# Start-up of the first attention batch: residual carried through PSUM, second batch's normalisation moved to GpSimd, its scores moved to another bank, fewer warm-up matmuls

A Trainium2 kernel in raw Bass, reviewed for correctness before it was run.

## The reference

~~~python
import numpy as np
import jax
import jax.numpy as jnp
def _softmax(x, axis=-1):
    return jax.nn.softmax(x, axis=axis)
def _gelu(x):
    return jax.nn.gelu(x, approximate=True)
def _silu(x):
    return jax.nn.silu(x)
def _sigmoid(x):
    return jax.nn.sigmoid(x)
def _layernorm(x, axis=-1, eps=1e-05):
    m = jnp.mean(x, axis=axis, keepdims=True)
    v = jnp.var(x, axis=axis, keepdims=True)
    return (x - m) / jnp.sqrt(v + eps)
def _scatter_add(tgt, idx, src, axis=0):
    return tgt.at[idx].add(src)
def _segment_sum(src, seg, n):
    return jax.ops.segment_sum(src, seg, n)
kernel_name = 'mk_xattn_ffn_d1_seqx_r4_f8169c'
def setup_inputs(seed: int=0):
    np.random.seed(seed)
    _w = jnp.asarray
    def _rec_inputs():
        import jax
        import jax.numpy as jnp
        _rk = jax.random.key(seed)
        x = -0.000125 + 0.9999 * jax.random.normal(jax.random.fold_in(_rk, 1), (8, 256, 256), jnp.float32)
        _lenS = 256 - jax.random.randint(jax.random.fold_in(_rk, 7), (8,), 0, max(1, 256 // 4) + 1, jnp.int32)
        _lenS2 = 120 - jax.random.randint(jax.random.fold_in(_rk, 8), (8,), 0, max(1, 120 // 4) + 1, jnp.int32)
        _ctx_1024P = jax.random.normal(jax.random.fold_in(_rk, 11), (8, 16, 256), jnp.float32)
        _ctx_1024c = jax.random.dirichlet(jax.random.fold_in(_rk, 511), 0.3 * jnp.ones((16,), jnp.float32), (8, 120))
        _ctx_1024t = jnp.einsum('bsk,bkd->bsd', _ctx_1024c, _ctx_1024P)
        _ctx_1024t = _ctx_1024t * jax.lax.rsqrt(jnp.mean(jnp.square(_ctx_1024t)) + 1e-12) * 0.953939
        ctx_1024 = -1.78809e-06 + 0.0312453 * (_ctx_1024t + 0.3 * jax.random.normal(jax.random.fold_in(_rk, 611), (8, 120, 256), jnp.float32))
        return (x, ctx_1024)
    x, ctx_1024 = _rec_inputs()
    def _L0_xattn_setup():
        import jax, jax.numpy as jnp
        import numpy as np
        E, T, H, F = (16, 512, 256, 1024)
        key = jax.random.key(seed)
        kx, k1, k2, k3 = jax.random.split(key, 4)
        s = 1.0 / np.sqrt(H)
        return {'x': jax.random.normal(kx, (E, T, H), dtype=jnp.float32), 'w1': jax.random.normal(k1, (E, F, H), dtype=jnp.float32) * s, 'v1': jax.random.normal(k2, (E, F, H), dtype=jnp.float32) * s, 'w2': jax.random.normal(k3, (E, F, H), dtype=jnp.float32) * s}
    _L0_xattn_all = _L0_xattn_setup()
    _L0_xattn_in = {k: v for k, v in _L0_xattn_all.items() if k in ()}
    del _L0_xattn_all
    def _L0_ffn_setup():
        import jax, jax.numpy as jnp
        import numpy as np
        D_IN, D_HID = (256, 1024)
        def _ternary(key, shape):
            return jax.random.randint(key, shape, -1, 2).astype(jnp.float32)
        def _tlin(x, w, s):
            return jnp.einsum('bsi,oi->bso', x, w) * s
        key = jax.random.key(seed)
        ks = jax.random.split(key, 12)
        inv = lambda fan: 1.0 / np.sqrt(fan).astype(np.float32)
        return {'x': jax.random.normal(ks[0], (4, 512, D_IN), dtype=jnp.float32), 'w1_w': _ternary(ks[1], (D_HID, D_IN)), 'w1_s': jax.random.uniform(ks[2], (D_HID,), dtype=jnp.float32) * inv(D_IN), 'w2_w': _ternary(ks[3], (D_HID, D_IN)), 'w2_s': jax.random.uniform(ks[4], (D_HID,), dtype=jnp.float32) * inv(D_IN), 'h1_w': _ternary(ks[5], (D_HID, D_HID)), 'h1_s': jax.random.uniform(ks[6], (D_HID,), dtype=jnp.float32) * inv(D_HID), 'h2_w': _ternary(ks[7], (D_HID, D_HID)), 'h2_s': jax.random.uniform(ks[8], (D_HID,), dtype=jnp.float32) * inv(D_HID), 'w3_w': _ternary(ks[9], (D_IN, D_HID)), 'w3_s': jax.random.uniform(ks[10], (D_IN,), dtype=jnp.float32) * inv(D_HID)}
    _L0_ffn_all = _L0_ffn_setup()
    _L0_ffn_in = {k: v for k, v in _L0_ffn_all.items() if k in ('w1_w', 'w1_s', 'w2_w', 'w2_s', 'h1_w', 'h1_s', 'h2_w', 'h2_s', 'w3_w', 'w3_s')}
    del _L0_ffn_all
    return {'x': x, 'ctx_1024': ctx_1024, 'L0_ffn_w1_w': _L0_ffn_in['w1_w'], 'L0_ffn_w1_s': _L0_ffn_in['w1_s'], 'L0_ffn_w2_w': _L0_ffn_in['w2_w'], 'L0_ffn_w2_s': _L0_ffn_in['w2_s'], 'L0_ffn_h1_w': _L0_ffn_in['h1_w'], 'L0_ffn_h1_s': _L0_ffn_in['h1_s'], 'L0_ffn_h2_w': _L0_ffn_in['h2_w'], 'L0_ffn_h2_s': _L0_ffn_in['h2_s'], 'L0_ffn_w3_w': _L0_ffn_in['w3_w'], 'L0_ffn_w3_s': _L0_ffn_in['w3_s']}
def reference(x, ctx_1024, L0_ffn_w1_w, L0_ffn_w1_s, L0_ffn_w2_w, L0_ffn_w2_s, L0_ffn_h1_w, L0_ffn_h1_s, L0_ffn_h2_w, L0_ffn_h2_s, L0_ffn_w3_w, L0_ffn_w3_s):
    import jax
    import jax.numpy as jnp
    def _L0_xattn_ref(x, w1, v1, w2):
        import jax, jax.numpy as jnp
        import numpy as np
        E, T, H, F = (16, 512, 256, 1024)
        x1 = jnp.einsum('eth,efh->etf', x, w1)
        x2 = jnp.einsum('eth,efh->etf', x, v1)
        h = jax.nn.gelu(x1, approximate=True) * x2
        return jnp.einsum('etf,efh->eth', h, w2)
    def _L0_ffn_ref(x, w1_w, w1_s, w2_w, w2_s, h1_w, h1_s, h2_w, h2_s, w3_w, w3_s):
        import jax, jax.numpy as jnp
        import numpy as np
        D_IN, D_HID = (256, 1024)
        def _ternary(key, shape):
            return jax.random.randint(key, shape, -1, 2).astype(jnp.float32)
        def _tlin(x, w, s):
            return jnp.einsum('bsi,oi->bso', x, w) * s
        h = jax.nn.silu(_tlin(x, w1_w, w1_s)) * _tlin(x, w2_w, w2_s)
        h = jax.nn.gelu(_tlin(h, h1_w, h1_s), approximate=False)
        h = jax.nn.gelu(_tlin(h, h2_w, h2_s), approximate=False)
        return _tlin(h, w3_w, w3_s)
    x = x + _L0_xattn_ref(_layernorm(x, axis=-1), ctx_1024, ctx_1024, ctx_1024)
    x = x + _L0_ffn_ref(_layernorm(x, axis=-1), L0_ffn_w1_w, L0_ffn_w1_s, L0_ffn_w2_w, L0_ffn_w2_s, L0_ffn_h1_w, L0_ffn_h1_s, L0_ffn_h2_w, L0_ffn_h2_s, L0_ffn_w3_w, L0_ffn_w3_s)
    return x
_drawn_inputs = setup_inputs
def setup_inputs(seed=0):
    import zlib
    import numpy as np
    out = dict(_drawn_inputs(seed))
    spreads = {}
    factors = {}
    for name, (base, spread) in spreads.items():
        noise = np.random.default_rng([zlib.crc32(name.encode()), seed]).standard_normal(out[name].shape)
        drawn = base * np.exp(spread * noise) if base else spread * noise
        out[name] = jnp.asarray(drawn.astype(out[name].dtype))
    for name, factor in factors.items():
        out[name] = (out[name] * factor).astype(out[name].dtype)
    return out
~~~

## The kernel before

This version passed the check below.

Parts that the change does not touch are left out, as marked.

~~~python
import concourse.bass as bass
from concourse import mybir
from contextlib import ExitStack
NB = 8
TB = 256
D = 256
S = 120
F = 1024
NT = 4
TT = 512
NC = 2
EPS = 1e-5
NP = 7
ORDER = {0: (0, 5, 1, 2, 3, 4, 6), 1: (0, 1, 2, 3, 4, 5, 6)}
FRESH = {0: (0, 1), 1: (0, 1, 5)}
BLOCK = {0: 0, 5: 1, 6: 3}
STORED = {2: 0, 3: 1, 4: 2, 1: 3}
FILLED = {(0, 0): 0, (0, 1): 28, (0, 2): 56, (1, 0): 72, (1, 1): 100, (1, 2): 128, (2, 0): 144}
ENTRIES = {(0, 0): 0, (0, 1): 7, (0, 2): 14, (1, 0): 15, (1, 1): 22, (1, 2): 29}
RING = 8
WRING = 3
SMALL = 1.0 / 32
GUARDS = 6
TURN = ((4, 5, 6, 7, 0, 1), (6, 7, 0, 1, 4, 5))
TURN0 = (6, 7, 0, 1, 4, 5)
FIRST = (0, 1, 4, 5)
SETS = ((6, 7, 0, 1), (2, 3, 4, 5))
SPIN = (18, 1, 1, 2)
def xattn_ffn(nc, x, ctx_tok, ctx_feat, w12, h1, h2, w3, cols, s3, out):
    f32, f32r, u16, i32 = mybir.dt.float32, mybir.dt.float32r, mybir.dt.uint16, mybir.dt.int32
    bf16, f16 = mybir.dt.bfloat16, mybir.dt.float16
    ALU, ACT = mybir.AluOpType, mybir.ActivationFunctionType
    AX = mybir.AxisListType
    ctx = ExitStack()
    with ctx:
        def sb(name, shape, dt, where=ctx):
            return where.enter_context(nc.sbuf_tensor(name, shape, dt))
        def sem(name):
            return ctx.enter_context(nc.semaphore(name))
# ... lines 40 to 44 left out
        fl = sb("fl", [128, 22 + GUARDS], f32)
        mag = sb("mag", [128, 24], f32)
        most = sb("most", [128, 3], f32)
        ft = sb("ft", [1, 2], f32)
        spare = sb("spare", [128, 2], f32)
        pad = sb("pad", [128, 256], bf16)
        early = ExitStack()
        with early:
            gw = {n: sb(f"g_{n}", sh, f32, early) for n, sh in
                  (("w1", [128, 2, F]), ("w2", [128, 2, F]), ("h1", [128, 4, 4, 512]), ("h2", [128, 4, 4, 512]),
                   ("w3", [128, 8, D]))}
            gx = sb("gx", [128, 2, D], f32, early)
            gct = sb("gct", [S, D], f32, early)
# ... lines 58 to 72 left out
        H = [sb("H0", [128, 8, 2, TT], f32), sb("H1", [128, 8, 2, TT], f32)]
        TH = sb("TH", [128, RING, TT], f16)
        TL = sb("TL", [128, RING, TT], f32r)
        WR = [sb(f"WR{i}", [128, 4 * 512], f32r) for i in range(WRING)]
        WB = [sb(f"WB{i}", [128, 4 * 512], bf16) for i in range(WRING)]
        W12 = sb("W12", [128, 2, 2, 2, 512], f32r)
        X = sb("X", [128, 2, 2, 2, TT], f32r)
        SLY = sb("SLY", [128, 4, TT], f32)
        SL, Y = SLY[:, 0:2, :], SLY[:, 2:4, :]
# ... lines 82 to 90 left out
        wS = {n: nc.dram_tensor(f"blocks_{n}", [len(STORED), 128, 4, 512], bf16, kind="Internal").ap() for n in ("h1", "h2")}
        P = [ctx.enter_context(nc.psum_tensor(f"P{i}", [128, 512], f32)) for i in range(8)]
# ... lines 93 to 101 left out
        s_S = [sem(f"s_S{i}") for i in range(4)]
        s_w = [sem(f"s_w{i}") for i in range(WRING)]
        s_wb = [sem(f"s_wb{i}") for i in range(WRING)]
        s_conv, s_th = sem("s_conv"), sem("s_th")
        s_q, s_qa, s_most, s_gd = sem("s_q"), sem("s_qa"), sem("s_most"), sem("s_gd")
        s_chk = [sem(f"s_chk{i}") for i in range(4)]
        s_id, s_one, s_mh, s_eps, s_pad = sem("s_id"), sem("s_one"), sem("s_mh"), sem("s_eps"), sem("s_pad")
        s_st = [sem("s_st1"), sem("s_st2")]
        s_mv = [sem("s_mv1"), sem("s_mv2")]
        s_rs = [sem("s_rs1"), sem("s_rs2")]
        s_xn = [sem("s_xn1"), sem("s_xn2")]
        s_tr = [sem("s_tr1"), sem("s_tr2")]
        s_xt, s_gl, s_X0 = sem("s_xt"), sem("s_gl"), sem("s_X0")
        s_s, s_o = sem("s_s"), sem("s_o")
        e_mv, e_rs, e_xn, e_tr, e_xt, e_s = (sem(f"e_{n}") for n in ("mv", "rs", "xn", "tr", "xt", "s"))
        e_gl, e_h, e_o, e_x2, e_X0 = (sem(f"e_{n}") for n in ("gl", "h", "o", "x2", "X0"))
        s_h, s_x2, s_X1 = sem("s_h"), sem("s_x2"), sem("s_X1")
        s_mm1, s_sl, s_g = sem("s_mm1"), sem("s_sl"), sem("s_g")
        s_td, s_hi, s_lo, s_tf, s_pre = sem("s_td"), sem("s_hi"), sem("s_lo"), sem("s_tf"), sem("s_pre")
        s_p, s_sn, s_cd, s_ge = sem("s_p"), sem("s_sn"), sem("s_cd"), sem("s_ge")
        s_m4, s_y, s_y2, s_out = sem("s_m4"), sem("s_y"), sem("s_y2"), sem("s_out")
        s_ab, s_fl, s_fp, s_ft = sem("s_ab"), sem("s_fl"), sem("s_fp"), sem("s_ft")
        g_w, g_in, g_out = sem("g_w"), sem("g_in"), sem("g_out")
        g_st, g_mv, g_ve, g_rs, g_xn, g_tr = (sem(f"g_{n}") for n in ("st", "mv", "ve", "rs", "xn", "tr"))
        g_xt, g_s, g_gl, g_h, g_o, g_x2 = (sem(f"g_{n}") for n in ("xt", "s", "gl", "h", "o", "x2"))
        g_m, g_sl, g_A, g_B, g_C, g_m3, g_y, g_y2 = (sem(f"g_{n}") for n in ("m", "sl", "A", "B", "C", "m3", "y", "y2"))
        x_v = x.rearrange("(b p j) d -> b p j d", j=2, p=128)
        out_v = out.rearrange("(b p j) d -> b p j d", j=2, p=128)
        def side(b):
            return P[2 + b % 2]
        def piece(j):
            return P[(2, 5)[j]]
        def half_done(eng, j, early, n, late):
            if j == 0:
                eng.wait_ge(early, n)
            else:
                eng.wait_ge(late, 1)
        def gate_no(t, m, p=1):
            return 8 * p + m if t == 0 else 8 + 8 * t + m
# ... lines 141 to 144 left out
        LOWER_FIRST = {(0, 2), (0, 4)} | {(1, p) for p in (0, 2, 4, 6)}
# ... lines 146 to 172 left out
        KEPT = {0: 0, 1: 4, 2: 8}
        ADDED = {(0, 0): 0, (0, 1): 8, (1, 0): 20, (1, 1): 28}
        TOTAL = {(0, 1): 0, (1, 1): 4, (0, 0): 8}
# ... lines 176 to 179 left out
        MADE = 1
# ... lines 181 to 187 left out
        GELU = ({(0, 0): 0, (0, 1): 4, (1, 1): 8, (1, 0): 12}, {(0, 1): 0, (1, 1): 4, (0, 0): 8, (1, 0): 12})
# ... lines 189 to 195 left out
        PLAIN = {0: (0, 0), 3: (1, 1), 5: (1, 0)}
        SUMS = {1: ((0, 1), (0, 0), (0, 0), 0), 2: ((1, 1), (0, 0), (0, 0), 4), 6: ((1, 0), (0, 0), (0, 0), 8),
# ... lines 198 to 200 left out
        PAIRS = ((0, 0), (0, 1), (1, 1), (1, 0))
# ... lines 202 to 208 left out
        TESTS = 22
        BESIDE = {(0, 0, 6): (0, 1), (0, 1, 0): (2,), (0, 1, 1): (3,), (0, 1, 2): (4,), (0, 1, 3): (5,),
# ... lines 211 to 240 left out
        def _(eng):
# ... lines 242 to 311 left out
            for j in range(4):
                eng.wait_ge(s_y2, 6 + j + 1)
                eng.dma_start(out_v[4 + j // 2, :, j % 2, :], xs[:, 8 + j, :]).then_inc(s_out, 16)
            eng.wait_ge(s_ft, 1)
            v = eng.value_load(ft[0:1, 0:1].bitcast(i32))
# ... lines 317 to 334 left out
        def _(eng):
            eng.memset(mhalf[:, :], -0.5).then_inc(s_mh, 1)
            eng.memset(ident[:, :], 0.0).then_inc(s_id, 1)
            eng.wait_ge(s_id, 1)
            eng.affine_select(out=ident[:, :], in_=ident[:, :], compare_op=ALU.not_equal, fill=1.0,
# ... lines 340 to 342 left out
            def rstd(norm, b):
                eng.wait_ge(s_mv[norm], b + 1)
                eng.tensor_tensor(rs[:, norm, b % 4, :], mv[:, norm, b % 4, :, 1], mhalf[:, :], ALU.pow).then_inc(s_rs[norm], 1)
            def rstd_half(norm, j):
                half_done(eng, j, e_mv, norm + 1, s_mv[norm])
                eng.tensor_tensor(rs[:, norm, 0, j:j + 1], mv[:, norm, 0, j, 1:2], mhalf[:, 0:1],
                                  ALU.pow).then_inc(e_rs if j == 0 else s_rs[norm], 1)
            def load_w12(i):
                eng.dma_start(W12[:, i, :, :, :], w12[:, i, :, :, :]).then_inc(s_w12[i], 16)
            def place(r):
# ... lines 353 to 383 left out
                eng.dma_start(upper_place(r), wS[("h1", "h2")[L]][STORED[s]].rearrange("p k o -> p (k o)")).then_inc(s_wb[r % WRING], 16)
                if r >= WRING:
                    reuse(eng, r - WRING)
                eng.dma_start(place(r), wS[("h1", "h2")[L]][STORED[s]].rearrange("p k o -> p (k o)")).then_inc(s_w[r % WRING], 16)
            rstd_half(0, 0)
            rstd_half(0, 1)
            for i in range(2):
                load_w12(i)
            rstd(0, 1)
            eng.wait_ge(s_rs[0], 2)
            eng.tensor_scalar(xn[0][:, 1, 0, :], xs[:, 2, :], mv[:, 0, 1, 0, 0:1], rs[:, 0, 1, 0:1],
                              ALU.subtract, ALU.mult).then_inc(e_xn, 1)
            rstd_half(1, 0)
            rstd_half(1, 1)
            rstd(1, 1)
            load_upper_block(0, h1, BLOCK[0])
            rstd(0, 2)
            load_upper_block(MADE, h1, BLOCK[5])
            load_block(0, h1, BLOCK[0])
            load_raw(0)
            rstd(0, 3)
# ... lines 405 to 441 left out
            with eng.If(v != 0):
                for b in range(NB):
                    for norm in range(2):
                        n = 2 * b + norm + 1
                        eng.wait_ge(g_mv, n)
                        eng.tensor_scalar(grs[:, :], gmv[:, :, 1], EPS, None, ALU.add).then_inc(g_ve, 1)
                        eng.wait_ge(g_ve, n)
                        eng.tensor_tensor(grs[:, :], grs[:, :], mhalf[:, :], ALU.pow).then_inc(g_rs, 1)
        @block.scalar
        def _(eng):
# ... lines 452 to 454 left out
            def table(func):
                eng.activation(spare[:, :], mhalf[:, :], func)
            def copy_t(b):
                eng.wait_ge(s_tr[0], b + 1)
                if b >= 2:
                    eng.wait_ge(s_s, b - 1)
                eng.activation(xt[:, b % 2, :, :], side(b)[:, :].rearrange("p (c t) -> p c t", c=2),
                               ACT.Copy).then_inc(s_xt, 1)
            def act_s(b):
                eng.wait_ge(s_s, b + 1)
                if b >= 2:
                    eng.wait_ge(s_h, b - 1)
                eng.activation(gl[:, b % 2, :], side(b)[0:S, 0:TB], ACT.Gelu_apprx_tanh).then_inc(s_gl, 1)
            def first(b):
                t = b // 2
                eng.wait_ge(s_tr[1], b + 1)
                if t >= 2 and b % 2 == 0:
                    eng.wait_ge(s_mm1, 16 * t)
                eng.activation(X[:, t % 2, 0, :, (b % 2) * TB:(b % 2 + 1) * TB],
                               side(b)[:, :].rearrange("p (c t) -> p c t", c=2), ACT.Copy).then_inc(s_X0, 1)
            def copy_half(j):
                half_done(eng, j, e_tr, 1, s_tr[0])
                eng.activation(xt[:, 0, :, j * 128:(j + 1) * 128], piece(j)[:, 0:TB].rearrange("p (c t) -> p c t", c=2),
                               ACT.Copy).then_inc(e_xt if j == 0 else s_xt, 1)
            def act_half(j):
                half_done(eng, j, e_s, 1, s_s)
                eng.activation(gl[:, 0, j * 128:(j + 1) * 128], piece(j)[0:S, 0:128],
                               ACT.Gelu_apprx_tanh).then_inc(e_gl if j == 0 else s_gl, 1)
            def first_half(j):
                half_done(eng, j, e_tr, 2, s_tr[1])
                eng.activation(X[:, 0, 0, :, j * 128:(j + 1) * 128], piece(j)[:, 0:TB].rearrange("p (c t) -> p c t", c=2),
                               ACT.Copy).then_inc(e_X0 if j == 0 else s_X0, 1)
            def silu(t, m, p=1):
                g = gate_no(t, m, p)
                eng.wait_ge(s_mm1, 2 * g + 1)
# ... lines 490 to 493 left out
                at = tokens1(t, p)
                eng.activation(SL[:, g % 2, at], bank1(t, 2 * m, p)[:, at], ACT.Silu, scale=sc[:, m:m + 1]).then_inc(s_sl, 1)
            def hi(c, L, s, kk):
                f = fill(c, L, s, kk)
# ... lines 498 to 501 left out
                if f >= RING:
                    eng.wait_ge(s_th, f - RING + 1)
                    eng.wait_ge(s_lo, f - RING + 1)
                eng.activation(TH[:, f % RING, :], operand(c, L, s, kk), ACT.Copy).then_inc(s_hi, 1)
            def hi4(c, half, k):
                f = fill4(c, half, k)
                gelu_done(eng, c, 1, k, half)
                eng.wait_ge(s_th, f - RING + 1)
                eng.wait_ge(s_lo, f - RING + 1)
                eng.activation(TH[:, f % RING, :], target(c, 1)[:, k, half, :], ACT.Copy, scale=SMALL).then_inc(s_hi, 1)
            def make_rounded(half):
                eng.wait_ge(s_wb[MADE], 16)
                at = slice(half * 1024, (half + 1) * 1024)
                eng.activation(WR[MADE][:, at], WB[MADE][:, at], ACT.Copy).then_inc(s_conv, 1)
            def snap(c, L, s, m):
                to = ({0: (1, 0), 1: (1, 1), 2: (0, 1)}, {0: (0, 0), 1: (1, 0), 2: (0, 1)})[L][s]
                product_done(eng, c, L, s, m)
                if (c, L, s) in ((0, 0, 1), (0, 0, 2)):
                    raw_left(eng, s + 1)
                eng.activation(tile(target(c, L), to, m), bank(c, L, s, m)[:, :], ACT.Copy).then_inc(s_sn, 1)
            def put_back(c, m):
                consumed_last(eng, 2 * c + 1, SETS[0][m])
                eng.activation(bank(c, 0, 2, m)[:, :], tile(target(c, 0), (1, 0), m), ACT.Copy).then_inc(s_pre, 1)
            def gelu(c, L, blk, m):
                col = 16 + 8 * L + 4 * blk[0] + m
# ... lines 527 to 533 left out
                else:
                    added(eng, c, L, blk, m)
                    src = to
                eng.activation(to, src, ACT.Gelu, scale=sc[:, col:col + 1]).then_inc(s_ge, 1)
            def early_products(c):
                act_s(4 * c + 2)
# ... lines 540 to 620 left out
                        magnitude(BESIDE1[t, m])
            table(ACT.Gelu_apprx_tanh)
            copy_half(0)
            copy_half(1)
            act_half(0)
            act_half(1)
            copy_t(1)
            act_s(1)
            first_half(0)
            first_half(1)
            table(ACT.Silu)
            eng.wait_ge(s_sc, 16)
            layer1(0)
            early_products(0)
            layer1(1)
            late_products(0)
            for c in range(NC):
# ... lines 638 to 663 left out
            with eng.If(v != 0):
                with eng.Fori(0, NB) as b:
                    eng.wait_ge(g_tr, 2 * b + 1)
                    eng.activation(gxt[:, :, :], P[0][:, :].rearrange("p (c t) -> p c t", c=2), ACT.Copy).then_inc(g_xt, 1)
                    eng.wait_ge(g_s, b + 1)
                    eng.activation(ggl[:, :], P[1][0:S, 0:TB], ACT.Gelu_apprx_tanh).then_inc(g_gl, 1)
                    eng.wait_ge(g_tr, 2 * b + 2)
                    eng.activation(gX[:, :, :], P[0][:, :].rearrange("p (c t) -> p c t", c=2), ACT.Copy).then_inc(g_xt, 1)
                    for m in range(8):
                        eng.wait_ge(g_m, 24 * b + m + 1)
                        eng.activation(gSL[:, :], P[3][:, 0:TB], ACT.Silu, scale=sc[:, m:m + 1]).then_inc(g_sl, 1)
                    for n, (dst, done) in enumerate(((gB, g_B), (gA, g_C))):
                        for m in range(8):
                            eng.wait_ge(g_m, 24 * b + 8 + 8 * n + m + 1)
                            col = 16 + 8 * n + m
                            eng.activation(dst[:, m, :], P[3][:, 0:TB], ACT.Gelu, scale=sc[:, col:col + 1]).then_inc(done, 1)
        @block.vector
        def _(eng):
# ... lines 682 to 684 left out
            def spread(norm, b):
                if norm == 0:
                    eng.wait_ge(s_x[b], 16)
                for j in range(2):
                    eng.bn_stats(st[:, norm, b % 4, j, 0:6], xs[:, 2 * b + j, :]).then_inc(s_st[norm], 1)
            def gather(norm, b):
                eng.wait_ge(s_st[norm], 2 * b + 2)
                for j in range(2):
                    last = eng.bn_aggr(mv[:, norm, b % 4, j, :], st[:, norm, b % 4, j, :])
                last.then_inc(s_mv[norm], 1)
            def scale(norm, b):
                if b >= 2:
                    eng.wait_ge(s_tr[norm], b - 1)
                eng.wait_ge(s_mv[norm], b + 1)
                eng.wait_ge(s_rs[norm], b + 1)
                for j in range(1 if (norm, b) == (0, 1) else 0, 2):
                    eng.tensor_scalar(xn[norm][:, b % 2, j, :], xs[:, 2 * b + j, :], mv[:, norm, b % 4, j, 0:1],
                                      rs[:, norm, b % 4, j:j + 1], ALU.subtract, ALU.mult).then_inc(s_xn[norm], 1)
            def stats_half(j):
                eng.wait_ge(s_x0[j], 16)
                eng.bn_stats(st[:, 0, 0, j, 0:6], xs[:, j, :]).then_inc(s_st[0], 1)
                eng.wait_ge(s_st[0], j + 1)
                eng.bn_aggr(mv[:, 0, 0, j, :], st[:, 0, 0, j, :]).then_inc(e_mv if j == 0 else s_mv[0], 1)
            def spread_half(j):
                half_done(eng, j, e_x2, 1, s_x2)
                eng.bn_stats(st[:, 1, 0, j, 0:6], xs[:, j, :]).then_inc(s_st[1], 1)
            def gather_half(j):
                eng.wait_ge(s_st[1], j + 1)
                eng.bn_aggr(mv[:, 1, 0, j, :], st[:, 1, 0, j, :]).then_inc(e_mv if j == 0 else s_mv[1], 1)
            def scale_half(norm, j):
                half_done(eng, j, e_mv, norm + 1, s_mv[norm])
                half_done(eng, j, e_rs, norm + 1, s_rs[norm])
                eng.tensor_scalar(xn[norm][:, 0, j, :], xs[:, j, :], mv[:, norm, 0, j, 0:1], rs[:, norm, 0, j:j + 1],
                                  ALU.subtract, ALU.mult).then_inc(s_xn[norm], 1)
            def gate_half(j):
                half_done(eng, j, e_gl, 1, s_gl)
                at = slice(j * 128, (j + 1) * 128)
                eng.tensor_tensor(hh[:, 0, at], piece(j)[0:S, 0:128], gl[:, 0, at],
                                  ALU.mult).then_inc(e_h if j == 0 else s_h, 1)
            def add_half(j):
                half_done(eng, j, e_o, 1, s_o)
                done = e_x2 if j == 0 else s_x2
                eng.tensor_tensor(xs[:, j, :], piece(j)[:, 0:D], xs[:, j, :], ALU.add).then_inc(done, 1)
            def second_half(j):
                half_done(eng, j, e_X0, 1, s_X0)
                at = slice(j * 128, (j + 1) * 128)
                last = eng.tensor_tensor(X[:, 0, 1, :, at], piece(j)[:, 0:TB].rearrange("p (c t) -> p c t", c=2),
                                         X[:, 0, 0, :, at].bitcast(f32), ALU.subtract)
                if j == 1:
                    last.then_inc(s_X1, 1)
            def gate(b):
                eng.wait_ge(s_gl, b + 1)
                if b >= 2:
                    eng.wait_ge(s_o, b - 1)
                eng.tensor_tensor(hh[:, b % 2, :], side(b)[0:S, 0:TB], gl[:, b % 2, :], ALU.mult).then_inc(s_h, 1)
            def resid(b):
                add_in(b)
                stats(1, b)
            def add_in(b):
                eng.wait_ge(s_o, b + 1)
                r = xs[:, 2 * b:2 * b + 2, :]
                eng.tensor_tensor(r, side(b)[:, :].rearrange("p (j d) -> p j d", j=2), r, ALU.add).then_inc(s_x2, 1)
                eng.wait_ge(s_x2, b + 1)
            def second(b):
                t = b // 2
                eng.wait_ge(s_X0, b + 1)
                at = slice((b % 2) * TB, (b % 2 + 1) * TB)
                eng.tensor_tensor(X[:, t % 2, 1, :, at], side(b)[:, :].rearrange("p (c t) -> p c t", c=2),
                                  X[:, t % 2, 0, :, at].bitcast(f32), ALU.subtract).then_inc(s_X1, 1)
            def both(t, m, p=1):
                g = gate_no(t, m, p)
# ... lines 756 to 760 left out
                eng.scalar_tensor_tensor(out=source(t // 2, 0)[:, m, t % 2, at], in0=bank1(t, 2 * m + 1, p)[:, at],
                                         scalar=sc[:, 8 + m:9 + m], in1=SL[:, g % 2, at],
                                         op0=ALU.mult, op1=ALU.mult).then_inc(s_g, 1)
            def add(c, L, s, kk):
                one, two, to, at = SUMS[s]
                src = source(c, L)
# ... lines 767 to 777 left out
                if s == 4:
                    eng.wait_ge(s_td, n + kk + 1)
                eng.tensor_tensor(tile(src, to, kk), tile(src, one, kk), tile(src, two, kk), ALU.subtract).then_inc(s_td, 1)
            def lo(c, L, s, kk):
                f = fill(c, L, s, kk)
# ... lines 783 to 785 left out
                eng.tensor_tensor(TL[:, f % RING, :], operand(c, L, s, kk), TH[:, f % RING, :],
                                  ALU.subtract).then_inc(s_lo, 1)
            def lo4(c, half, k):
                f = fill4(c, half, k)
                eng.wait_ge(s_hi, f + 1)
                eng.wait_ge(s_tf, f - RING + 1)
                eng.scalar_tensor_tensor(out=TL[:, f % RING, :], in0=target(c, 1)[:, k, half, :], scalar=SMALL,
                                         in1=TH[:, f % RING, :], op0=ALU.mult, op1=ALU.subtract).then_inc(s_lo, 1)
            def guard():
                eng.tensor_tensor(mag[:, 0:8], sc[:, 0:8], sc[:, 8:16], ALU.mult).then_inc(s_q, 1)
                eng.scalar_tensor_tensor(out=mag[:, 8:24], in0=sc[:, 16:32], scalar=-1.0, in1=sc[:, 16:32],
                                         op0=ALU.mult, op1=ALU.max).then_inc(s_qa, 1)
                eng.wait_ge(s_q, 1)
                eng.scalar_tensor_tensor(out=mag[:, 0:8], in0=mag[:, 0:8], scalar=-1.0, in1=mag[:, 0:8],
                                         op0=ALU.mult, op1=ALU.max).then_inc(s_qa, 1)
                eng.wait_ge(s_qa, 2)
                eng.tensor_reduce(most[:, :], mag[:, :].rearrange("p (v m) -> p v m", v=3), AX.X, ALU.max).then_inc(s_most, 1)
                eng.wait_ge(s_most, 1)
                for at, (low, high) in ((slice(0, 1), (2.0 ** -20, 2.0 ** -8)), (slice(1, 3), (2.0 ** -12, 0.06))):
                    n = TESTS + 2 * at.start
                    eng.tensor_scalar(fl[:, n:n + at.stop - at.start], most[:, at], high, None, ALU.is_gt).then_inc(s_gd, 1)
                    n = n + at.stop - at.start
                    eng.tensor_scalar(fl[:, n:n + at.stop - at.start], most[:, at], low, None, ALU.is_lt).then_inc(s_gd, 1)
            def total(c, L, blk, m):
                to = tile(target(c, L), blk, m)
# ... lines 811 to 813 left out
                kept(eng, c, L, {(0, 1): 2, (1, 1): 1, (0, 0): 0}[blk], m)
                eng.tensor_tensor(to, bank(c, L, s, m)[:, :], other, ALU.add).then_inc(s_cd, 1)
            def test(i):
                eng.wait_ge(s_ab, i + 1)
# ... lines 818 to 909 left out
            def combine(p):
                r = raw(p)
                eng.wait_ge(s_raw[p], 32)
                eng.tensor_tensor(r[:, 3, :], r[:, 2, :], r[:, 3, :], ALU.add).then_inc(s_comb, 1)
                eng.tensor_tensor(r[:, 2, :], r[:, 0, :], r[:, 2, :], ALU.subtract).then_inc(s_comb, 1)
                eng.wait_ge(s_comb, 4 * p + 1)
                eng.tensor_tensor(r[:, 0, :], r[:, 3, :], r[:, 0, :], ALU.subtract).then_inc(s_comb, 1)
                eng.wait_ge(s_comb, 4 * p + 3)
                eng.tensor_tensor(r[:, 1, :], r[:, 1, :], r[:, 0, :], ALU.subtract).then_inc(s_comb, 1)
            def last(c, half, q):
                t = 2 * c + half
# ... lines 921 to 931 left out
                eng.scalar_tensor_tensor(out=y, in0=p[:, :].rearrange("p (j d) -> p j d", j=2), scalar=1.0 / SMALL,
                                         in1=s3b[:, :].rearrange("p (j d) -> p j d", j=1).broadcast_to([128, 2, D]),
                                         op0=ALU.mult, op1=ALU.mult).then_inc(s_y, 1)
                eng.wait_ge(s_y, n + 1)
                r = xs[:, 4 * t + 2 * q:4 * t + 2 * q + 2, :]
                eng.tensor_tensor(r, y, r, ALU.add).then_inc(s_y2, 1)
            def final(j):
                eng.wait_ge(s_m4, 3 + j + 1)
                at = slice((j % 2) * D, (j % 2 + 1) * D)
                eng.scalar_tensor_tensor(out=Y[:, j // 2, at], in0=P[(SETS[0] + SETS[1])[2 + j]][:, 0:D], scalar=1.0 / SMALL,
                                         in1=s3b[:, :], op0=ALU.mult, op1=ALU.mult).then_inc(s_y, 1)
                eng.wait_ge(s_y, 6 + j + 1)
                eng.tensor_tensor(xs[:, 8 + j, :], Y[:, j // 2, at], xs[:, 8 + j, :], ALU.add).then_inc(s_y2, 1)
            def layer1(t):
                for m in range(8 if t == 0 else 0):
# ... lines 947 to 973 left out
            eng.memset(pad[:, :], 0.0).then_inc(s_pad, 1)
            eng.memset(st[:, :, :, :, 6:8], 0.0).then_inc(s_eps, 1)
            eng.memset(st[:, :, :, :, 8:9], D * EPS).then_inc(s_eps, 1)
            eng.wait_ge(s_eps, 2)
            stats_half(0)
            stats_half(1)
            scale_half(0, 0)
            scale_half(0, 1)
            spread(0, 1)
            gather(0, 1)
            gate_half(0)
            scale(0, 1)
            gate_half(1)
            add_half(0)
            spread_half(0)
            add_half(1)
            gather_half(0)
            spread_half(1)
            gather_half(1)
            scale_half(1, 0)
            scale_half(1, 1)
            gate(1)
# ... lines 996 to 1040 left out
            with eng.If(v != 0):
                with eng.Fori(0, NB) as b:
                    eng.wait_ge(g_in, 48 * (b + 1))
                    for norm in range(2):
                        n = 2 * b + norm
                        if norm:
                            eng.wait_ge(g_o, b + 1)
                            eng.tensor_tensor(gx[:, :, :], P[2][:, :].rearrange("p (j d) -> p j d", j=2), gx[:, :, :], ALU.add).then_inc(g_x2, 1)
                            eng.wait_ge(g_x2, b + 1)
                        for j in range(2):
                            eng.bn_stats(gst[:, j, :], gx[:, j, :]).then_inc(g_st, 1)
                        eng.wait_ge(g_st, 2 * n + 2)
                        eng.memset(gz[:, :], 0.0)
# ... lines 1054 to 1058 left out
                        for j in range(2):
                            eng.tensor_scalar(gxn[:, j, :], gx[:, j, :], gmv[:, j, 0:1], grs[:, j:j + 1],
                                              ALU.subtract, ALU.mult).then_inc(g_xn, 1)
                        if norm == 0:
                            eng.wait_ge(g_gl, b + 1)
                            eng.tensor_tensor(ghh[:, :], P[1][0:S, 0:TB], ggl[:, :], ALU.mult).then_inc(g_h, 1)
                    for m in range(8):
                        eng.wait_ge(g_sl, 8 * b + m + 1)
                        eng.scalar_tensor_tensor(out=gA[:, m, :], in0=P[4][:, 0:TB], scalar=sc[:, 8 + m:9 + m], in1=gSL[:, :],
                                                 op0=ALU.mult, op1=ALU.mult).then_inc(g_A, 1)
                    eng.wait_ge(g_m3, b + 1)
                    for j in range(2):
                        eng.tensor_tensor(gy[:, j, :], P[5][:, j * D:(j + 1) * D], s3b[:, :], ALU.mult).then_inc(g_y, 1)
                    eng.wait_ge(g_y, 2 * b + 2)
                    eng.tensor_tensor(gx[:, :, :], gy[:, :, :], gx[:, :, :], ALU.add).then_inc(g_y2, 1)
        @block.tensor
        def _(eng):
            def turn(norm, b):
                if norm == 0 and b >= 2:
                    eng.wait_ge(s_X1, b - 1)
                if norm == 0 and b in (4, 5):
                    gelu_done(eng, 0, 1, b, 0)
                for j in range(2):
                    if (norm, b, j) == (0, 1, 0):
                        eng.wait_ge(e_xn, 1)
                    else:
                        eng.wait_ge(s_xn[norm], 2 * b + j + (0 if norm == 0 and b >= 1 else 1))
                    for c in range(2):
                        out_ = eng.transpose(side(b)[:, c * TB + j * 128:c * TB + (j + 1) * 128],
                                             xn[norm][:, b % 2, j, c * 128:(c + 1) * 128], ident[:, :])
                out_.then_inc(s_tr[norm], 1)
            def score(b):
                eng.wait_ge(s_cf[b // 2], 16)
                eng.wait_ge(s_xt, b + 1)
                for c in range(2):
                    out_ = eng.matmul(side(b)[0:S, 0:TB], cf[:, (b // 2) % 2, b % 2, c, :], xt[:, b % 2, c, :],
                                      start=(c == 0), stop=(c == 1))
                out_.then_inc(s_s, 1)
            def weigh(b):
                eng.wait_ge(s_ct[b // 2], 16)
                eng.wait_ge(s_h, b + 1)
                for j in range(2):
                    out_ = eng.matmul(side(b)[:, j * D:(j + 1) * D], hh[:, b % 2, j * 128:(j + 1) * 128],
                                      ct[0:S, (b // 2) % 2, b % 2, :], start=True, stop=True)
                out_.then_inc(s_o, 1)
            def first_free(t, i, p=1):
                c = t // 2
# ... lines 1106 to 1237 left out
            def layer4_lower(c, half, k, js=range(4)):
# ... lines 1239 to 1243 left out
                for j in js:
# ... lines 1245 to 1248 left out
                    elif j == 3:
                        out_.then_inc(s_tf, 1)
            def spin(n):
                for _ in range(n):
                    eng.matmul(P[0][:, 0:256], pad[:, 0:128], pad[:, :], start=True, stop=True)
# ... lines 1254 to 1277 left out
            def layer1(t):
                if t == 0:
                    eng.wait_ge(s_X1, 1)
                    for i in range(16):
                        if i % 8 == 0:
                            eng.wait_ge(s_w12[i // 8], 16)
                        if i >= 6:
                            consumed(eng, 0, i - 6, 0)
                        group(0, i, 0).then_inc(s_mm1, 1)
                        if i == 9:
                            turn(1, 1)
                        if i == 12:
                            turn(0, 2)
                eng.wait_ge(s_X1, 2 * t + 2)
                for i in range(16):
                    first_free(t, i)
                    group(t, i).then_inc(s_mm1, 1)
                    attend(t, i)
            def turn_half(norm, j):
                eng.wait_ge(s_xn[norm], j + 1)
                for c in range(2):
                    out_ = eng.transpose(piece(j)[:, c * 128:(c + 1) * 128], xn[norm][:, 0, j, c * 128:(c + 1) * 128], ident[:, :])
                out_.then_inc(e_tr if j == 0 else s_tr[norm], 1)
            def score_half(j):
                eng.wait_ge(e_cf, 16)
                half_done(eng, j, e_xt, 1, s_xt)
                for c in range(2):
                    out_ = eng.matmul(piece(j)[0:S, 0:128], cf[:, 0, 0, c, :], xt[:, 0, c, j * 128:(j + 1) * 128],
                                      start=(c == 0), stop=(c == 1))
                out_.then_inc(e_s if j == 0 else s_s, 1)
            def weigh_half(j):
                eng.wait_ge(e_ct, 16)
                half_done(eng, j, e_h, 1, s_h)
                eng.matmul(piece(j)[:, 0:D], hh[:, 0, j * 128:(j + 1) * 128], ct[0:S, 0, 0, :],
                           start=True, stop=True).then_inc(e_o if j == 0 else s_o, 1)
            eng.wait_ge(s_pad, 1)
            spin(SPIN[0])
            eng.wait_ge(s_id, 2)
            turn_half(0, 0)
            turn_half(0, 1)
            score_half(0)
            score_half(1)
            spin(SPIN[1])
            weigh_half(0)
            spin(SPIN[2])
            weigh_half(1)
            spin(SPIN[3])
            turn(0, 1)
            score(1)
            turn_half(1, 0)
            turn_half(1, 1)
            weigh(1)
            for c in range(NC):
# ... lines 1331 to 1338 left out
                for half in (1, 0):
                    if (c, half) == (1, 0):
# ... lines 1341 to 1346 left out
                        eng.wait_ge(s_gd, 4)
                        eng.matmul(P[SETS[1][3]][0:1, 0:TESTS + GUARDS], ones[:, :], fl[:, :], start=True, stop=True).then_inc(s_fp, 1)
                        for j in range(4):
                            for k in range(4, 8):
# ... lines 1351 to 1365 left out
            with eng.If(v != 0):
                eng.wait_ge(g_w, 16 * 7)
                for b in range(NB):
# ... lines 1369 to 1394 left out
                    for i, (n, src, ready, done) in enumerate((("h1", gA, g_A, g_B), ("h2", gB, g_B, g_C))):
                        eng.wait_ge(ready, 8 * (b + 1))
                        for m in range(8):
                            if m:
                                eng.wait_ge(done, 8 * b + m)
                            for k in range(8):
                                blk = k // 4 + 2 * (m // 4)
# ... lines 1402 to 1410 left out
_INS = ["x", "ctx_tok", "ctx_feat", "w12", "h1", "h2", "w3", "cols", "s3"]
def kernel(x, ctx_1024, L0_ffn_w1_w, L0_ffn_w1_s, L0_ffn_w2_w, L0_ffn_w2_s, L0_ffn_h1_w, L0_ffn_h1_s,
# ... lines 1413 to 1436 left out
    for name in _INS:
        a = np.ascontiguousarray(arrays[name])
        given[f"in_{name}"] = a
        args.append(nc.dram_tensor(f"in_{name}", a.shape, mybir.dt.from_np(a.dtype), kind="ExternalInput").ap())
    args.append(nc.dram_tensor("out", (NB * TB, D), mybir.dt.float32, kind="ExternalOutput").ap())
# ... lines 1442 to 1445 left out
~~~

## The change

The change shortens the chain that leads from the first loads to the first feed-forward matmuls. The first batch's residual is put into PSUM by an identity matmul, and the attention output is accumulated onto it. VectorE can then take statistics and normalise straight from PSUM, while ScalarE copies the sum back into `xs` off the critical path. GpSimd normalises both halves of batch 1 with a negated mean, batch 1's scores go to P[0] so that they can start after the first copied chunk, and the second W12 load and some warm-up matmuls are moved or dropped.

~~~diff
--- before.py
+++ after.py
@@ -24,9 +24,9 @@
 TURN = ((4, 5, 6, 7, 0, 1), (6, 7, 0, 1, 4, 5))
 TURN0 = (6, 7, 0, 1, 4, 5)
 FIRST = (0, 1, 4, 5)
 SETS = ((6, 7, 0, 1), (2, 3, 4, 5))
-SPIN = (18, 1, 1, 2)
+SPIN = (13, 1)
 def xattn_ffn(nc, x, ctx_tok, ctx_feat, w12, h1, h2, w3, cols, s3, out):
     f32, f32r, u16, i32 = mybir.dt.float32, mybir.dt.float32r, mybir.dt.uint16, mybir.dt.int32
     bf16, f16 = mybir.dt.bfloat16, mybir.dt.float16
     ALU, ACT = mybir.AluOpType, mybir.ActivationFunctionType
@@ -47,8 +47,9 @@
         most = sb("most", [128, 3], f32)
         ft = sb("ft", [1, 2], f32)
         spare = sb("spare", [128, 2], f32)
         pad = sb("pad", [128, 256], bf16)
+        nm = sb("nm", [128, 2], f32)
         early = ExitStack()
         with early:
             gw = {n: sb(f"g_{n}", sh, f32, early) for n, sh in
                   (("w1", [128, 2, F]), ("w2", [128, 2, F]), ("h1", [128, 4, 4, 512]), ("h2", [128, 4, 4, 512]),
@@ -104,8 +105,9 @@
         s_wb = [sem(f"s_wb{i}") for i in range(WRING)]
         s_conv, s_th = sem("s_conv"), sem("s_th")
         s_q, s_qa, s_most, s_gd = sem("s_q"), sem("s_qa"), sem("s_most"), sem("s_gd")
         s_chk = [sem(f"s_chk{i}") for i in range(4)]
+        s_nm, s_keep = sem("s_nm"), [sem("s_keep0"), sem("s_keep1")]
         s_id, s_one, s_mh, s_eps, s_pad = sem("s_id"), sem("s_one"), sem("s_mh"), sem("s_eps"), sem("s_pad")
         s_st = [sem("s_st1"), sem("s_st2")]
         s_mv = [sem("s_mv1"), sem("s_mv2")]
         s_rs = [sem("s_rs1"), sem("s_rs2")]
@@ -113,9 +115,9 @@
         s_tr = [sem("s_tr1"), sem("s_tr2")]
         s_xt, s_gl, s_X0 = sem("s_xt"), sem("s_gl"), sem("s_X0")
         s_s, s_o = sem("s_s"), sem("s_o")
         e_mv, e_rs, e_xn, e_tr, e_xt, e_s = (sem(f"e_{n}") for n in ("mv", "rs", "xn", "tr", "xt", "s"))
-        e_gl, e_h, e_o, e_x2, e_X0 = (sem(f"e_{n}") for n in ("gl", "h", "o", "x2", "X0"))
+        e_gl, e_h, e_o, e_X0 = (sem(f"e_{n}") for n in ("gl", "h", "o", "X0"))
         s_h, s_x2, s_X1 = sem("s_h"), sem("s_x2"), sem("s_X1")
         s_mm1, s_sl, s_g = sem("s_mm1"), sem("s_sl"), sem("s_g")
         s_td, s_hi, s_lo, s_tf, s_pre = sem("s_td"), sem("s_hi"), sem("s_lo"), sem("s_tf"), sem("s_pre")
         s_p, s_sn, s_cd, s_ge = sem("s_p"), sem("s_sn"), sem("s_cd"), sem("s_ge")
@@ -128,10 +130,14 @@
         x_v = x.rearrange("(b p j) d -> b p j d", j=2, p=128)
         out_v = out.rearrange("(b p j) d -> b p j d", j=2, p=128)
         def side(b):
             return P[2 + b % 2]
+        def scored(b):
+            return (P[0] if b == 1 else side(b))[0:S, 0:TB]
         def piece(j):
             return P[(2, 5)[j]]
+        def carried(j):
+            return P[(1, 4)[j]][:, 0:D]
         def half_done(eng, j, early, n, late):
             if j == 0:
                 eng.wait_ge(early, n)
             else:
@@ -386,16 +392,18 @@
                     reuse(eng, r - WRING)
                 eng.dma_start(place(r), wS[("h1", "h2")[L]][STORED[s]].rearrange("p k o -> p (k o)")).then_inc(s_w[r % WRING], 16)
             rstd_half(0, 0)
             rstd_half(0, 1)
-            for i in range(2):
-                load_w12(i)
+            load_w12(0)
             rstd(0, 1)
             eng.wait_ge(s_rs[0], 2)
-            eng.tensor_scalar(xn[0][:, 1, 0, :], xs[:, 2, :], mv[:, 0, 1, 0, 0:1], rs[:, 0, 1, 0:1],
-                              ALU.subtract, ALU.mult).then_inc(e_xn, 1)
+            eng.wait_ge(s_nm, 1)
+            for j in range(2):
+                eng.tensor_scalar(xn[0][:, 1, j, :], xs[:, 2 + j, :], nm[:, j:j + 1], rs[:, 0, 1, j:j + 1],
+                                  ALU.add, ALU.mult).then_inc(e_xn, 1)
             rstd_half(1, 0)
             rstd_half(1, 1)
+            load_w12(1)
             rstd(1, 1)
             load_upper_block(0, h1, BLOCK[0])
             rstd(0, 2)
             load_upper_block(MADE, h1, BLOCK[5])
@@ -463,9 +471,9 @@
             def act_s(b):
                 eng.wait_ge(s_s, b + 1)
                 if b >= 2:
                     eng.wait_ge(s_h, b - 1)
-                eng.activation(gl[:, b % 2, :], side(b)[0:S, 0:TB], ACT.Gelu_apprx_tanh).then_inc(s_gl, 1)
+                eng.activation(gl[:, b % 2, :], scored(b), ACT.Gelu_apprx_tanh).then_inc(s_gl, 1)
             def first(b):
                 t = b // 2
                 eng.wait_ge(s_tr[1], b + 1)
                 if t >= 2 and b % 2 == 0:
@@ -479,8 +487,15 @@
             def act_half(j):
                 half_done(eng, j, e_s, 1, s_s)
                 eng.activation(gl[:, 0, j * 128:(j + 1) * 128], piece(j)[0:S, 0:128],
                                ACT.Gelu_apprx_tanh).then_inc(e_gl if j == 0 else s_gl, 1)
+            def copy_t_by_chunk():
+                eng.wait_ge(s_tr[0], 2)
+                for c in range(2):
+                    eng.activation(xt[:, 1, c, :], side(1)[:, c * TB:(c + 1) * TB], ACT.Copy).then_inc((e_xt, s_xt)[c], 1)
+            def keep_half(j):
+                eng.wait_ge(s_xn[1], j + 1)
+                eng.activation(xs[:, j, :], carried(j), ACT.Copy).then_inc(s_keep[j], 1)
             def first_half(j):
                 half_done(eng, j, e_tr, 2, s_tr[1])
                 eng.activation(X[:, 0, 0, :, j * 128:(j + 1) * 128], piece(j)[:, 0:TB].rearrange("p (c t) -> p c t", c=2),
                                ACT.Copy).then_inc(e_X0 if j == 0 else s_X0, 1)
@@ -623,12 +638,14 @@
             copy_half(0)
             copy_half(1)
             act_half(0)
             act_half(1)
-            copy_t(1)
+            copy_t_by_chunk()
+            keep_half(0)
             act_s(1)
             first_half(0)
             first_half(1)
+            keep_half(1)
             table(ACT.Silu)
             eng.wait_ge(s_sc, 16)
             layer1(0)
             early_products(0)
@@ -696,36 +713,32 @@
                 if b >= 2:
                     eng.wait_ge(s_tr[norm], b - 1)
                 eng.wait_ge(s_mv[norm], b + 1)
                 eng.wait_ge(s_rs[norm], b + 1)
-                for j in range(1 if (norm, b) == (0, 1) else 0, 2):
+                for j in range(2):
                     eng.tensor_scalar(xn[norm][:, b % 2, j, :], xs[:, 2 * b + j, :], mv[:, norm, b % 4, j, 0:1],
                                       rs[:, norm, b % 4, j:j + 1], ALU.subtract, ALU.mult).then_inc(s_xn[norm], 1)
             def stats_half(j):
                 eng.wait_ge(s_x0[j], 16)
                 eng.bn_stats(st[:, 0, 0, j, 0:6], xs[:, j, :]).then_inc(s_st[0], 1)
                 eng.wait_ge(s_st[0], j + 1)
                 eng.bn_aggr(mv[:, 0, 0, j, :], st[:, 0, 0, j, :]).then_inc(e_mv if j == 0 else s_mv[0], 1)
             def spread_half(j):
-                half_done(eng, j, e_x2, 1, s_x2)
-                eng.bn_stats(st[:, 1, 0, j, 0:6], xs[:, j, :]).then_inc(s_st[1], 1)
+                half_done(eng, j, e_o, 1, s_o)
+                eng.bn_stats(st[:, 1, 0, j, 0:6], carried(j)).then_inc(s_st[1], 1)
             def gather_half(j):
                 eng.wait_ge(s_st[1], j + 1)
                 eng.bn_aggr(mv[:, 1, 0, j, :], st[:, 1, 0, j, :]).then_inc(e_mv if j == 0 else s_mv[1], 1)
             def scale_half(norm, j):
                 half_done(eng, j, e_mv, norm + 1, s_mv[norm])
                 half_done(eng, j, e_rs, norm + 1, s_rs[norm])
-                eng.tensor_scalar(xn[norm][:, 0, j, :], xs[:, j, :], mv[:, norm, 0, j, 0:1], rs[:, norm, 0, j:j + 1],
+                eng.tensor_scalar(xn[norm][:, 0, j, :], carried(j) if norm else xs[:, j, :], mv[:, norm, 0, j, 0:1], rs[:, norm, 0, j:j + 1],
                                   ALU.subtract, ALU.mult).then_inc(s_xn[norm], 1)
             def gate_half(j):
                 half_done(eng, j, e_gl, 1, s_gl)
                 at = slice(j * 128, (j + 1) * 128)
                 eng.tensor_tensor(hh[:, 0, at], piece(j)[0:S, 0:128], gl[:, 0, at],
                                   ALU.mult).then_inc(e_h if j == 0 else s_h, 1)
-            def add_half(j):
-                half_done(eng, j, e_o, 1, s_o)
-                done = e_x2 if j == 0 else s_x2
-                eng.tensor_tensor(xs[:, j, :], piece(j)[:, 0:D], xs[:, j, :], ALU.add).then_inc(done, 1)
             def second_half(j):
                 half_done(eng, j, e_X0, 1, s_X0)
                 at = slice(j * 128, (j + 1) * 128)
                 last = eng.tensor_tensor(X[:, 0, 1, :, at], piece(j)[:, 0:TB].rearrange("p (c t) -> p c t", c=2),
@@ -735,17 +748,17 @@
             def gate(b):
                 eng.wait_ge(s_gl, b + 1)
                 if b >= 2:
                     eng.wait_ge(s_o, b - 1)
-                eng.tensor_tensor(hh[:, b % 2, :], side(b)[0:S, 0:TB], gl[:, b % 2, :], ALU.mult).then_inc(s_h, 1)
+                eng.tensor_tensor(hh[:, b % 2, :], scored(b), gl[:, b % 2, :], ALU.mult).then_inc(s_h, 1)
             def resid(b):
                 add_in(b)
                 stats(1, b)
             def add_in(b):
                 eng.wait_ge(s_o, b + 1)
                 r = xs[:, 2 * b:2 * b + 2, :]
                 eng.tensor_tensor(r, side(b)[:, :].rearrange("p (j d) -> p j d", j=2), r, ALU.add).then_inc(s_x2, 1)
-                eng.wait_ge(s_x2, b + 1)
+                eng.wait_ge(s_x2, b)
             def second(b):
                 t = b // 2
                 eng.wait_ge(s_X0, b + 1)
                 at = slice((b % 2) * TB, (b % 2 + 1) * TB)
@@ -980,14 +993,13 @@
             scale_half(0, 0)
             scale_half(0, 1)
             spread(0, 1)
             gather(0, 1)
+            eng.wait_ge(s_mv[0], 2)
+            eng.tensor_scalar(nm[:, :], mv[:, 0, 1, :, 0], -1.0, None, ALU.mult).then_inc(s_nm, 1)
             gate_half(0)
-            scale(0, 1)
             gate_half(1)
-            add_half(0)
             spread_half(0)
-            add_half(1)
             gather_half(0)
             spread_half(1)
             gather_half(1)
             scale_half(1, 0)
@@ -1078,21 +1090,24 @@
                     eng.wait_ge(s_X1, b - 1)
                 if norm == 0 and b in (4, 5):
                     gelu_done(eng, 0, 1, b, 0)
                 for j in range(2):
-                    if (norm, b, j) == (0, 1, 0):
-                        eng.wait_ge(e_xn, 1)
+                    if (norm, b) == (0, 1):
+                        eng.wait_ge(e_xn, j + 1)
                     else:
-                        eng.wait_ge(s_xn[norm], 2 * b + j + (0 if norm == 0 and b >= 1 else 1))
+                        eng.wait_ge(s_xn[norm], 2 * b + j + (-1 if norm == 0 else 1))
                     for c in range(2):
                         out_ = eng.transpose(side(b)[:, c * TB + j * 128:c * TB + (j + 1) * 128],
                                              xn[norm][:, b % 2, j, c * 128:(c + 1) * 128], ident[:, :])
                 out_.then_inc(s_tr[norm], 1)
             def score(b):
                 eng.wait_ge(s_cf[b // 2], 16)
-                eng.wait_ge(s_xt, b + 1)
+                if b != 1:
+                    eng.wait_ge(s_xt, b + 1)
                 for c in range(2):
-                    out_ = eng.matmul(side(b)[0:S, 0:TB], cf[:, (b // 2) % 2, b % 2, c, :], xt[:, b % 2, c, :],
+                    if b == 1:
+                        eng.wait_ge(*((e_xt, 2), (s_xt, 2))[c])
+                    out_ = eng.matmul(scored(b), cf[:, (b // 2) % 2, b % 2, c, :], xt[:, b % 2, c, :],
                                       start=(c == 0), stop=(c == 1))
                 out_.then_inc(s_s, 1)
             def weigh(b):
                 eng.wait_ge(s_ct[b // 2], 16)
@@ -1280,8 +1295,10 @@
                     eng.wait_ge(s_X1, 1)
                     for i in range(16):
                         if i % 8 == 0:
                             eng.wait_ge(s_w12[i // 8], 16)
+                        if i in (3, 4):
+                            eng.wait_ge(s_keep[i - 3], 1)
                         if i >= 6:
                             consumed(eng, 0, i - 6, 0)
                         group(0, i, 0).then_inc(s_mm1, 1)
                         if i == 9:
@@ -1292,8 +1309,11 @@
                 for i in range(16):
                     first_free(t, i)
                     group(t, i).then_inc(s_mm1, 1)
                     attend(t, i)
+            def carry_half(j):
+                eng.wait_ge(s_x0[j], 16)
+                eng.matmul(carried(j), ident[:, :], xs[:, j, :], start=True, stop=False)
             def turn_half(norm, j):
                 eng.wait_ge(s_xn[norm], j + 1)
                 for c in range(2):
                     out_ = eng.transpose(piece(j)[:, c * 128:(c + 1) * 128], xn[norm][:, 0, j, c * 128:(c + 1) * 128], ident[:, :])
@@ -1307,22 +1327,22 @@
                 out_.then_inc(e_s if j == 0 else s_s, 1)
             def weigh_half(j):
                 eng.wait_ge(e_ct, 16)
                 half_done(eng, j, e_h, 1, s_h)
-                eng.matmul(piece(j)[:, 0:D], hh[:, 0, j * 128:(j + 1) * 128], ct[0:S, 0, 0, :],
-                           start=True, stop=True).then_inc(e_o if j == 0 else s_o, 1)
+                eng.matmul(carried(j), hh[:, 0, j * 128:(j + 1) * 128], ct[0:S, 0, 0, :],
+                           start=False, stop=True).then_inc(e_o if j == 0 else s_o, 1)
             eng.wait_ge(s_pad, 1)
             spin(SPIN[0])
             eng.wait_ge(s_id, 2)
+            carry_half(0)
+            spin(SPIN[1])
             turn_half(0, 0)
             turn_half(0, 1)
             score_half(0)
             score_half(1)
-            spin(SPIN[1])
+            carry_half(1)
             weigh_half(0)
-            spin(SPIN[2])
             weigh_half(1)
-            spin(SPIN[3])
             turn(0, 1)
             score(1)
             turn_half(1, 0)
             turn_half(1, 1)
~~~

## The check

The check is the build for the chip, then a run in the instruction-level simulator with its race detector on. The run must end, and the outputs must be finite and agree with the reference within bounds. The ways it can end:

A. it passes
B. a data race: two accesses to the same memory (SBUF, PSUM or DRAM) that nothing orders, a PSUM bank conflict among them
C. a semaphore race: a wait that different increments can meet, or an increment or clear that is not ordered with a wait and can change what the wait sees
D. deadlock or hang: instructions wait on each other for ever, whether the build finds the cycle, the simulator stops, or the run times out
E. NaN or inf turns up in an output or on the way
F. wrong values: finite, but they differ from the reference by more than the check allows
G. a read of memory that was never written or still holds another tile's data, or an access out of bounds
H. the build refuses the kernel: no space, an operand or instruction that the hardware rules do not allow, or a check of the builder such as low-precision accumulation
I. the chip stops the program with an error

## The review, before the run

**P[1] and P[4], the carried residual (highest risk).**
- PE writes with `carry_half(j)` (`start=True, stop=False`), and `weigh_half(j)` adds with `start=False`. The matmuls between them touch only P[0], P[2] and P[5], apart from the other half's carry or addition in its own bank. The written-bits therefore survive, and both matmuls cover 128 partitions × 256 columns.
- VectorE reads in `spread_half` after `e_o` or `s_o`, then in `scale_half(1, j)`.
- ScalarE reads in `keep_half(j)` only after `s_xn[1] >= j+1`, when both VectorE reads of that bank are finished. No ScalarE/VectorE collision follows.
- The next writers follow TURN0 = (6,7,0,1,4,5): group 3 takes P[1] and group 4 takes P[4]. `if i in (3, 4): eng.wait_ge(s_keep[i - 3], 1)` guards exactly those two.

**P[0].**
- Spins and `score(1)` are both PE, in order.
- ScalarE reads after `s_s >= 2`, and VectorE's `gate(1)` after `s_gl >= 2`.
- Group 2 writes P[0] again after `weigh(1)` has waited on `s_h >= 2`, so both reads are over.

**P[3], P[2] and P[5].**
- `weigh(1)` overwrites the P[3] transposes only after both chunk copies, through `s_xt`, scores, gelu and gate.
- `turn_half(1, j)` overwrites the scores in `piece(j)` after `weigh_half(j)` waited for the gate that read them.
- Group 5 is behind `s_X1 >= 1`.

**xs[:, 0:2].**
- ScalarE now writes it. PE's carry read is ordered before that through `weigh_half`, `e_o`/`s_o` and `s_xn[1]`. VectorE's own reads are earlier in its stream.
- The later residual add in `last` comes after PE waited on both `s_keep` semaphores and signalled onward through `s_mm1` and `s_m4`.

**xs[:, 2:4] and xn[0][:, 1].**
- GpSimd reads after `s_mv[0] >= 2`, which follows VectorE's wait on `s_x[1]`.
- `add_in(1)` overwrites `xs` after `s_o >= 2`, and PE reached that only past `e_xn >= 2`.
- `scale(0, 3)` reuses the xn slot after `s_tr[0] >= 2`.
- `nm` has one writer, fenced by `s_nm`. `rs` is fenced by `s_rs[0] >= 2`.

**Counts.**
- `s_xn[0]`: 2 from the halves, none from batch 1, then 2 per batch. Batch 2 waits for 3 and 4, batch 7 for 13 and 14. The total is 14.
- `e_xn`: 2 increments, waits of 1 and 2.
- `e_xt`: `copy_half(0)` gives 1 and chunk 0 gives 2. `s_xt`: `copy_half(1)` gives 1 and chunk 1 gives 2, so `copy_t(2)` still gives 3.
- `s_x2`: `add_half` is gone, so `add_in(b)` brings it to b, matching `wait_ge(s_x2, b)`.
- `s_o`, `s_h`, `s_gl`, `s_tr` and `e_mv` keep their counts. Every changed semaphore is raised by one engine in order.

**Deadlock.**
- ScalarE stops at `keep_half(0)` for `scale_half(1, 0)`. That needs `weigh_half(1)` and GpSimd's `rstd_half(1, 0)`, and neither needs a later ScalarE instruction.
- GpSimd needs `s_nm`, which VectorE raises before `gate_half(0)`.
- `load_w12(1)` moves behind `rstd_half(1, 1)`. PE needs it only at group 8.
- PE reaches groups 3 and 4 after `s_X1`, and ScalarE's `keep_half(1)` needs nothing from those groups.

**Types and numerics.**
- The identity matmul uses float32 operands. The flag matmul on `ones` and `fl` appears to be a float32 matmul already.
- Identity times x adds only zeros. The Trainium skill's PSUM page says accumulation follows the written-bits, so the seed comes from PE, as it must.
- `(x + (-m)) * r` equals the old form.
- `bn_stats` and `tensor_scalar` each take one PSUM tensor input.

**Least trust.** The lines not shown deserve the least: a leftover wait on `s_x2` or `s_xn[0]` with the old count would hang. SBUF room for `nm` and two more semaphores net are also unseen. The `xs` hand-over to ScalarE is the most delicate visible place, and it closes.

Chances: A 88%, B 4%, C 1%, D 2%, E 0.5%, F 1.5%, G 1%, H 1.5%, I 0.5%.

Forecast: A.

## The result

The version passed the check. It also gave the right result on a Trainium2 chip.

## Which parts matter

Each of these was run through the same check:

- the change without its part at lines 1296 to 1324 (from `def turn_half(norm, j):`) of the kernel before: was refused by the build ("IndexError: tuple index out of range /   line 1459, in kernel: xattn_ffn(nc, *args) /   line 1086, in xattn_ffn: @block.tensor")

## Why

The check passed, so the account below is read from the code. Where the groups land is an inference: `bank1` and `group` are on lines left out. `TURN0 = (6, 7, 0, 1, 4, 5)` together with `if i in (3, 4)` says that group 3 takes P[1] and group 4 takes P[4].

**The sum in P[1] and P[4].** `carry_half(j)` writes x through the identity with `start=True, stop=False`. `weigh_half(j)` then adds to the same 256 columns with `start=False`. Both are PE instructions, in the order carry(0), carry(1), weigh(0), weigh(1). What lies between goes to P[0], P[2] and P[5], or is the other half's own bank. No second `start=True` clears the written-bits that the addition relies on. Had `weigh_half` kept its old `start=True`, on a chip it would have overwritten x and lost the residual (not run).

**Who reads the sum.** VectorE reads it in `spread_half(j)` behind `half_done(eng, j, e_o, 1, s_o)`, then in `scale_half(1, j)`. ScalarE reads it in `keep_half(j)` behind `eng.wait_ge(s_xn[1], j + 1)`. `scale_half(1, j)` raises that semaphore as VectorE's last read of the bank, so the two engines never read it together. PE may reuse the banks only after `eng.wait_ge(s_keep[i - 3], 1)`. Without that wait no printed line would hold group 4 back from `keep_half(1)`, which comes after `first_half(1)` on ScalarE (not run). For group 3 there is a second path: `keep_half(0)` comes before `act_s(1)` in ScalarE's stream, and `weigh(1)` waits, through `gate(1)`, for `act_s(1)`.

**xs[:, 0:2].** ScalarE now overwrites it. PE's read of it in `carry_half` precedes `weigh_half`, whose completion leads through `e_o` or `s_o` and VectorE to `s_xn[1]`.

**P[0].** The warm-up matmuls and `score(1)` are PE in order. ScalarE reads after `s_s` reaches 2, and VectorE's `gate(1)` reads after `s_gl` reaches 2 and raises `s_h` to 2. `weigh(1)` waits for that before layer 1 starts.

**Counts.**
- `s_xn[0]` gets 2 from the halves and 2 from each of batches 2 to 7, 14 in all. `2 * b + j + (-1 if norm == 0 else 1)` gives 14 for batch 7, j = 1. The old offset would ask for 15, which never comes (not run).
- `s_x2` now rises only in `add_in`, to b. The old `b + 1` after the increment would stop VectorE for good (not run).
- `e_xt` and `s_xt` each reach 2 after one half copy and one chunk copy, as `score(1)` waits. `s_xt` keeps its old total for later batches.
- `e_xn` gets 2 from GpSimd, against waits of 1 and 2.

**No cycle.** In code order ScalarE runs `copy_t_by_chunk`, `keep_half(0)`, `act_s(1)`. `keep_half(0)` waits for `scale_half(1, 0)`, which needs both `weigh_half` calls and GpSimd's `rstd_half(1, 0)`. `weigh_half(1)` needs `act_half(1)`, which is earlier on ScalarE. GpSimd's earlier wait on `s_nm` is met by VectorE before `gate_half(0)`.

**The run with a part left out** decides little. With that part taken away the build ended in "IndexError: tuple index out of range" within the tensor block. The likely source is the old `spin(SPIN[2])` meeting `SPIN = (13, 1)`. If so, it shows that the shorter tuple and the calls that index it have to change together, and it tests neither ordering nor accumulation. No single wait was removed in any run, so which waits are strictly needed is read from the code alone.

## On a chip

The result states that the version also gave the right result on a Trainium2 chip. The Trainium skill's PSUM page says that the written-bits act per 32-partition quadrant and column, and that colliding reads by two engines raise an error. Here both matmuls of each sum cover the same full 128 partitions and columns, and VectorE and ScalarE read the bank one after the other, so by the code neither rule is left to timing.

## The review in hindsight

The forecast was right. The deciding step was to follow P[1] and P[4] through every owner: PE carry, PE addition, VectorE statistics and scaling, ScalarE copy, then PE groups 3 and 4 behind `s_keep`. The other was to count the semaphores whose increments had been removed, `s_x2` and `s_xn[0]`, against their new waits.

At least two statements were firmer than their support. "The next writers follow TURN0" rests on a mapping in lines left out, though the guards at groups 3 and 4 fit it. "`s_o`, `s_h`, `s_gl`, `s_tr` and `e_mv` keep their counts" was stated without the counting. It holds in the printed code: the half functions and the batch 1 functions still raise each of them as before.

## What to carry to other kernels

When a residual is moved into a PSUM accumulation, check three things: the seed is written by TensorE with the start flag, the addition has none, and no other starting matmul, and no transpose of 1- or 2-byte elements whatever its flag, hits that bank and quadrant in between. Then list every engine that reads the bank, and find the wait that separates the readers from each other and from the next writer. When an instruction that raised a semaphore is removed or moves to another semaphore, recount every later wait on the old one up to the last trip. A tuple that is shortened has to be changed together with every index past its new end, as the refused build suggests.
